# A change to a kernel

A Trainium2 kernel in raw Bass for eight cores. Each change is traced through the code before it is run; then its result is given, and at the end why.

## The inputs

From the reference program:

~~~python
kernel_name = 'mk_seq_preln_d1_jaxref_1024_931f25'
def setup_inputs(seed: int = 0):
    np.random.seed(seed)
    _w = jnp.asarray
    def _L0_attn_setup():
        import jax, jax.numpy as jnp
        import numpy as np
        from jax.scipy.linalg import solve_triangular
        B, T, D = (4, 8192, 1024)
        HEAD_DIM = 128
        CHUNK = 64
        key = jax.random.key(seed)
        ks = jax.random.split(key, 8)
        H = D // HEAD_DIM
        x = jax.random.normal(ks[0], (B, T, D), dtype=jnp.float32)
        W_write = jax.random.normal(ks[1], (D, D), dtype=jnp.float32) * 0.02
        W_gate = jax.random.normal(ks[2], (H, D), dtype=jnp.float32) * 0.02
        W_out = jax.random.normal(ks[3], (D, D), dtype=jnp.float32) * 0.02
        W_beta = jax.random.normal(ks[4], (H, D), dtype=jnp.float32) * 0.02
        W_alpha = jax.random.normal(ks[5], (H, D), dtype=jnp.float32) * 0.02
        u = jax.random.uniform(ks[6], (H,), dtype=jnp.float32)
        dt = jnp.exp(u * (jnp.log(jnp.float32(0.1)) - jnp.log(jnp.float32(0.001))) + jnp.log(jnp.float32(0.001)))
        dt_bias = dt + jnp.log(-jnp.expm1(-dt))
        A_log = jnp.log(jax.random.uniform(ks[7], (H,), dtype=jnp.float32, minval=0.001, maxval=16.0))
        return {'x': x, 'W_write': W_write, 'W_gate': W_gate, 'W_out': W_out, 'W_beta': W_beta, 'W_alpha': W_alpha, 'dt_bias': dt_bias, 'A_log': A_log}
    _L0_attn_in = _L0_attn_setup()
    def _L0_ffn_setup():
        import jax, jax.numpy as jnp
        import numpy as np
        NUM_EXPERTS = 4
        key = jax.random.key(seed)
        ks = jax.random.split(key, 8)
        B, L, H = (8, 2048, 1024)
        F = 4 * H
        s = 0.02
        x = jax.random.normal(ks[0], (B, L, H), dtype=jnp.float32)
        Wr = jax.random.normal(ks[1], (H, NUM_EXPERTS), dtype=jnp.float32) * s
        br = jnp.zeros((NUM_EXPERTS,), dtype=jnp.float32)
        We1 = jax.random.normal(ks[2], (NUM_EXPERTS, H, F), dtype=jnp.float32) * s
        be1 = jnp.zeros((NUM_EXPERTS, F), dtype=jnp.float32)
        We2 = jax.random.normal(ks[3], (NUM_EXPERTS, F, H), dtype=jnp.float32) * s
        be2 = jnp.zeros((NUM_EXPERTS, H), dtype=jnp.float32)
        return {'x': x, 'Wr': Wr, 'br': br, 'We1': We1, 'be1': be1, 'We2': We2, 'be2': be2}
    _L0_ffn_in = _L0_ffn_setup()
    _d = {
        "L0_attn_x": _L0_attn_in["x"],
        "L0_attn_W_write": _L0_attn_in["W_write"],
        "L0_attn_W_gate": _L0_attn_in["W_gate"],
        "L0_attn_W_out": _L0_attn_in["W_out"],
        "L0_attn_W_beta": _L0_attn_in["W_beta"],
        "L0_attn_W_alpha": _L0_attn_in["W_alpha"],
        "L0_attn_dt_bias": _L0_attn_in["dt_bias"],
        "L0_attn_A_log": _L0_attn_in["A_log"],
        "L0_ffn_Wr": _L0_ffn_in["Wr"],
        "L0_ffn_br": _L0_ffn_in["br"],
        "L0_ffn_We1": _L0_ffn_in["We1"],
        "L0_ffn_be1": _L0_ffn_in["be1"],
        "L0_ffn_We2": _L0_ffn_in["We2"],
        "L0_ffn_be2": _L0_ffn_in["be2"],
    }
    _x0 = _d["L0_attn_x"]
    _d["L0_attn_x"] = jax.random.normal(jax.random.fold_in(jax.random.key(seed), 1), (8, 2048, 1024), dtype=_x0.dtype)
    del _x0
    return _d
~~~

## The kernel

This version passes the check below. Parts that the changes do not touch are left out, as marked.

~~~python
from contextlib import ExitStack
import numpy as np
import concourse.bass as bass
import concourse.mybir as mybir
from concourse.bass_utils import run_bass_kernel_spmd
F32 = mybir.dt.float32
BF16 = mybir.dt.bfloat16
I32 = mybir.dt.int32
U16 = mybir.dt.uint16
AF = mybir.ActivationFunctionType
ALU = mybir.AluOpType
AX = mybir.AxisListType
D = 1024
H = 8
KC = 8
# ... lines 16 to 53 left out
def build_nc(T):
    NCH = T // 128
# ... lines 56 to 73 left out
    with ExitStack() as st:
        def sem(name):
            return st.enter_context(nc.semaphore(name))
        w1 = [st.enter_context(nc.sbuf_tensor("w1_%d" % i, [128, NE * 512], BF16)).ap() for i in range(8)]
# ... lines 78 to 84 stand in the diff
        pos = [0]
        def take(cols, dt=F32):
            a = pos[0]
            pos[0] = a + (cols * size[dt] + 3) // 4 * 4
            assert pos[0] <= ABYTES, pos[0]
            return views[dt][:, a // size[dt]: a // size[dt] + cols]
        def take3(a, b, dt=F32):
            return take(a * b, dt).rearrange("p (a b) -> p a b", a=a)
        identb = take(128, BF16)
# ... lines 94 to 99 left out
        h1T = take(NT * 512, BF16).rearrange("p (s f t) -> p s f t", s=NT, f=4)
        h1 = take3(2, 512, BF16)
        oh8 = take3(NT, 128, BF16)
        bes = take(1024, BF16)
        be2s, be1s = bes[0:8], bes[32:40, 0:512]
        b1c = take(2 * 4 * NT).rearrange("p (b f s) -> p b f s", b=2, f=4)
        yacc = take3(NT, 1024)
# ... lines 107 to 112 stand in the diff
        pre = take(2 * (NCH + 1) * 4).rearrange("p (a n e) -> p a n e", a=2, n=NCH + 1)
        cge = take3(4, NCH)
        padt, bast = take(4), take(4)
        slot = take3(NCH, 4)
        slt, slp = take(NCH), take(NCH)
        geb = take3(NCH, 20)
        sidf = take(NCH)
        rhs57 = take(NCH * 57, BF16).rearrange("p (n c s) -> p n c s", n=NCH, c=3)
# ... lines 121 to 126 left out
        upto, after, ones = take(128), take(128), take(128)
        masked = take(128, BF16)
# ... lines 129 to 133 left out
        xr = take3(2, 1040, BF16)
        xsh = take3(2, 1040, BF16)
        xre = take3(2, 1024)
        xT = take(2 * 1024, BF16).rearrange("p (b k i) -> p b k i", b=2, k=KC)
# ... lines 138 to 151 left out
        dtE = take3(H, 128)
        EM = take(H * 256).rearrange("p (h a i) -> p h a i", h=H, a=2)
        kk, qq, qe = take3(H, 128, BF16), take3(H, 128, BF16), take3(H, 128, BF16)
        ken, kdw = take3(2, 1024, BF16), take3(2, 1024, BF16)
        KQ = take(H * 256, BF16).rearrange("p (h a i) -> p h a i", h=H, a=2)
        qeT = take(2 * 1024, BF16).rearrange("p (b h i) -> p b h i", b=2, h=H)
# ... lines 158 to 164 stand in the diff
        Sb = take(2 * 1024, BF16).rearrange("p (b h i) -> p b h i", b=2, h=H)
        x2 = take(1024)
        x2n = take(1024, BF16)
        junk = take(1024, BF16)
        sb6 = take3(2, 6)
        q2, l2, nm2 = take(1), take(1), take(1)
# ... lines 171 to 177 stand in the diff
        pkb = [p.bitcast(BF16) for p in pk]
        filled = [sem("filled%d" % i) for i in range(8)]
        emptied = [sem("emptied%d" % i) for i in range(8)]
        unit = {}
        turns = [0] * 8
        step = {"all": 0}
        def place(ring, *name):
            b = step["all"] % 8
            step["all"] += 1
            unit[name] = (b, turns[b])
            turns[b] += 1
            return unit[name]
# ... lines 190 to 192 left out
        def is_out(*name):
            b, j = unit[name]
            return emptied[b], j + 1
# ... lines 196 to 207 left out
        a_xln, v_sta, v_nm2, a_x2n = sem("a_xln"), sem("v_sta"), sem("v_nm2"), sem("a_x2n")
        v_ln2, v_rt = sem("v_ln2"), sem("v_rt")
        v_oh, v_ei, v_op, v_idx, v_oh8 = sem("v_oh"), sem("v_ei"), sem("v_op"), sem("v_idx"), sem("v_oh8")
        a_set, a_rn, a_ln, a_gb, a_r2 = sem("a_set"), sem("a_rn"), sem("a_ln"), sem("a_gb"), sem("a_r2")
        a_ee = sem("a_ee")
        g_set, g_dec, g_sd, g_dt, g_kq, g_sb, g_xres = (sem("g_set"), sem("g_dec"), sem("g_sd"), sem("g_dt"), sem("g_kq"),
                                                 sem("g_sb"), sem("g_xres"))
        g_em, g_qe, g_ken, g_r1, g_kdw, g_sc = (sem("g_em"), sem("g_qe"), sem("g_ken"), sem("g_r1"),
# ... lines 216 to 218 left out
        def prog_sync(e):
# ... lines 220 to 225 left out
            e.dma_start(xr_d[0:1], Sb.rearrange("p b h i -> p (b h i)")[0:1, 0:1040].bitcast(U16)).then_inc(d_z, 16)
            for it in range(-2, NCH + 2):
# ... lines 228 to 240 left out
                if 2 <= c < NCH:
                    e.wait_ge(a_xln, c - 1)
                    e.dma_start(xb[:, c % 2], dr["x"][c * 128:(c + 1) * 128]).then_inc(d_x[c % 2], 16)
                if 0 <= o < NCH:
                    if o >= 2:
                        e.wait_ge(*is_out("OP", o - 2, 1))
                    e.dma_start(xre[:, o % 2], dr["x"][o * 128:(o + 1) * 128]).then_inc(d_re[o % 2], 16)
                if a < NCH:
                    e.wait_ge(a_xln, a + 1)
                    e.dma_start(xr_d[a * 128 + 1:a * 128 + 129], xr[:, a % 2].bitcast(U16)).then_inc(d_xr, 16)
# ... lines 251 to 260 left out
                if 0 <= o < NCH:
                    e.wait_ge(*is_out("OP", o, 0))
                    e.wait_ge(*is_out("OP", o, 1))
                    e.dma_start(x2_d[o * 128:(o + 1) * 128], x2).then_inc(d_x2, 16)
            e.wait_ge(v_idx, 1)
# ... lines 266 to 271 left out
        def kept(k):
            return 128 - 2 ** k if k >= 4 else 128
# ... lines 274 to 280 stand in the diff
                e.wait_ge(*is_out("Q", n, k - 1, g))
# ... lines 282 to 290 stand in the diff
                if 2 <= k:
                    e.wait_ge(*is_out("P", n, k - 1, g))
                rows = 96 if k == 6 else 128
                for i, h in enumerate(hs):
                    m = e.matmul(pk[b][:, i * 128:i * 128 + kept(k)], P(h)[0:rows], Q(h)[0:rows, 0:kept(k)],
                                 start=True, stop=True)
                m.then_inc(filled[b], 1)
            if k <= 5:
                b, j = place("n", "P", n, k, g)
                e.wait_ge(emptied[b], j)
# ... lines 301 to 317 stand in the diff
            for h in range(8):
                m = e.transpose(pkb[b][:, h * 128:(h + 1) * 128], src(h), identb)
            m.then_inc(filled[b], 1)
        def pe_state(e, name, n, g, lhs, rhs, lhs2=None, rhs2=None):
            b, j = place("s", name, n, g)
            e.wait_ge(emptied[b], j)
            for i in range(4):
                h = 4 * g + i
                m = e.matmul(pk[b][:, i * 128:(i + 1) * 128], lhs(h), rhs(h), start=True, stop=lhs2 is None)
                if lhs2 is not None:
                    m = e.matmul(pk[b][:, i * 128:(i + 1) * 128], lhs2(h), rhs2(h), start=False, stop=True)
            m.then_inc(filled[b], 1)
        def pe_wide(e, name, n, half, lhs, w):
            b, j = place("s", name, n, half)
            e.wait_ge(emptied[b], j)
            for k in range(KC):
                m = e.matmul(pk[b][:, :], lhs(k), w[k][:, half * 512:(half + 1) * 512],
                             start=(k == 0), stop=(k == KC - 1))
            m.then_inc(filled[b], 1)
        def pe_gram(e, n, hp):
            b, j = place("s", "GA", n, hp)
            e.wait_ge(emptied[b], j)
            for i in range(2):
                h = 2 * hp + i
# ... lines 342 to 347 stand in the diff
            for it in range(-2, NCH + 1):
                n, b_, d, a = it, it + 1, it - 1, it + 2
                okn, okb, okd, oka = 0 <= n < NCH, 0 <= b_ < NCH, 0 <= d < NCH, a < NCH
                dp, bp, ap = d % 2, b_ % 2, a % 2
# ... lines 352 to 362 stand in the diff
                    if b_ == 0:
                        e.wait_ge(d_c, 16 * 6)
                    e.wait_ge(g_dec, b_ + 1)
                    b, j = place("s", "DS", b_)
                    e.wait_ge(emptied[b], j)
                    e.matmul(pk[b][:, 0:8], upto, dcy[:, bp], start=True, stop=True)
                    e.matmul(pk[b][:, 8:16], after, dcy[:, bp], start=True, stop=True)
                    e.matmul(pk[b][:, 16:24], ones, dcy[:, bp], start=True, stop=True).then_inc(filled[b], 1)
# ... lines 371 to 389 stand in the diff
                    pe_state(e, "B", d, 0, lambda h: kdw[:, dp, h * 128:(h + 1) * 128], lambda h: uu[:, h])
# ... lines 391 to 424 stand in the diff
                    e.wait_ge(emptied[b], j)
# ... lines 426 to 439 stand in the diff
                    if d == 0:
# ... lines 441 to 456 stand in the diff
                if a == 1:
                    e.wait_ge(d_ww, 128)
                    pe_wide(e, "V", 0, 0, lambda k: xT[:, 0, k], ww)
                    pe_wide(e, "V", 0, 1, lambda k: xT[:, 0, k], ww)
# ... lines 461 to 467 stand in the diff
                    for hp in range(4):
# ... lines 469 to 475 stand in the diff
            pe_ffn(e, expert)
        def pe_expert(e, expert, s):
# ... lines 478 to 480 left out
        def pe_route(e):
            e.wait_ge(v_oh, 1)
            b, j = place("s", "RK", 0)
            e.wait_ge(emptied[b], j)
            e.matmul(pk[b][:, 0:64], beforeb, ohb.rearrange("p n e -> p (n e)"), start=True, stop=True)
            e.matmul(pk[b][:, 64:128], onesb, ohb.rearrange("p n e -> p (n e)"),
                     start=True, stop=True).then_inc(filled[b], 1)
# ... lines 488 to 493 left out
            e.wait_ge(emptied[b], j)
# ... lines 495 to 497 left out
            m.then_inc(filled[b], 1)
# ... lines 499 to 504 left out
        def pe_gathered(e, s):
            e.wait_ge(d_xg[s % NSTG], 16 * (s // NSTG + 1))
            b, j = place("f", "xs", s)
            e.wait_ge(emptied[b], j)
            for k in range(KC):
                m = e.transpose(pkb[b][:, k * 128:(k + 1) * 128], stage[:, s % NSTG, k * 128:(k + 1) * 128], identb)
            m.then_inc(filled[b], 1)
        def pe_ffn(e, expert):
            e.wait_ge(v_oh8, 1)
            for g in range(FG):
# ... lines 515 to 517 left out
                e.wait_ge(emptied[b], j)
# ... lines 519 to 521 left out
                m.then_inc(filled[b], 1)
                if g == 0:
                    pe_gathered(e, 0)
                for s in range(NT + 1):
                    if s < NT:
                        if g == 0:
                            if s + 1 < NT:
                                pe_gathered(e, s + 1)
                            e.wait_ge(*is_out("xs", s))
                        b, j = place("f", "h1", g, s)
                        e.wait_ge(emptied[b], j)
# ... lines 533 to 537 left out
                        m.then_inc(filled[b], 1)
                        give_back(e, first, x)
                    if s > 0:
                        t = s - 1
                        e.wait_ge(*is_out("h1", g, t))
                        b, j = place("f", "hT", g, t)
                        e.wait_ge(emptied[b], j)
# ... lines 545 to 547 left out
                        m.then_inc(filled[b], 1)
# ... lines 549 to 551 left out
                for s in range(NT):
                    e.wait_ge(*is_out("hT", g, s))
                    first = len(nc.allocations)
                    x = e.snap(expert[s].val).with_bounds(min_val=0, max_val=512 * (NE - 1))
                    for half in range(2):
                        hd = slice(half * 512, half * 512 + 512)
                        b, j = place("f", "y", g, s, half)
                        e.wait_ge(emptied[b], j)
# ... lines 560 to 564 left out
                        m.then_inc(filled[b], 1)
                    give_back(e, first, x)
        def act_out(e, dst, src, *name):
            b, j = unit[name]
            e.wait_ge(filled[b], j + 1)
            e.copy(dst, src(b)).then_inc(emptied[b], 1)
        def flat(b):
            return pk[b].rearrange("p (h i) -> p h i", i=128)
        def flatb(b):
            return pkb[b].rearrange("p (h i) -> p h i", i=128)
        def act_square(e, n, k):
# ... lines 576 to 582 stand in the diff
        def prog_scalar(e):
            e.wait_ge(d_up, 16)
            for it in range(-2, NCH + 2):
                n, b_, d, a = it, it + 1, it - 1, it + 2
                okn, okb, okd, oka = 0 <= n < NCH, 0 <= b_ < NCH, 0 <= d < NCH, a < NCH
                r = it - 2
# ... lines 589 to 599 stand in the diff
                    e.activation(ee[:, b_ % 3], pk[b][:, 0:24], AF.Exp).then_inc(emptied[b], 1)
                if oka:
# ... lines 602 to 605 left out
                    e.activation(xr[:, a % 2, 1024:1040].bitcast(F32), l9[:, a % 2, 0:8], AF.Exp, scale=-0.5,
                                 bias=up20).then_inc(a_rn, 1)
                if it == -2:
                    e.wait_ge(d_c, 16 * 6)
                    e.activation(nexpa, nexpa, AF.Exp).then_inc(a_set, 1)
# ... lines 611 to 631 stand in the diff
                    act_square(e, n, 4)
                if okb:
                    for hp in range(4 if b_ else 0):
                        e.wait_ge(*is_out("GA", b_ - 1, hp))
# ... lines 636 to 647 stand in the diff
                    e.drain()
# ... lines 649 to 654 stand in the diff
                        e.wait_ge(d_x2n, 16 * r)
                    e.activation(x2n, x2, AF.Identity, scale=st2[:, r % 2], bias=nm2).then_inc(a_x2n, 1)
                if oka:
# ... lines 658 to 660 left out
                if okn:
                    act_square(e, n, 6)
                if okb:
                    act_out(e, qeT[:, b_ % 2], flatb, "QE", b_)
                    act_out(e, Q0, flatb, "Q0", b_)
            e.wait_ge(v_idx, 1)
            act_out(e, xsT[:, :, 0:128], flatb, "xs", 0)
            for g in range(FG):
                for s in range(NT):
                    if g == 0 and s + 1 < NT:
                        act_out(e, xsT[:, :, (s + 1) * 128:(s + 2) * 128], flatb, "xs", s + 1)
                    b, j = unit["h1", g, s]
                    e.wait_ge(filled[b], j + 1)
                    e.copy(h1[:, s % 2], pk[b]).then_inc(emptied[b], 1)
        def dve_norm_sums(v, a):
            x = xb[:, a % 2]
            v.wait_ge(d_x[a % 2], 16 * (a // 2 + 1))
            for h in range(H):
                v.bn_stats(s6[:, h], x[:, h * 128:(h + 1) * 128])
        def dve_norm(v, a):
# ... lines 681 to 693 left out
            v.scalar_tensor_tensor(dmv, dsq, 64.0, s6[:, :, 2::3], ALU.mult, ALU.add)
            v.drain()
            v.tensor_reduce(q[:, 0:8], dmv, AX.X, ALU.add)
            v.drain()
            v.tensor_scalar(q[:, 0:8], q[:, 0:8], r2, 1e-24, ALU.mult, ALU.max).then_inc(v_q9, 1)
        def dve_shift(v, a):
            m, s = mv[:, a % 2], sta[:, a]
# ... lines 701 to 715 stand in the diff
            v.tensor_copy(dst, src(b)).then_inc(emptied[b], 1)
        def dve_gram(v, n, hp):
            b, j = unit["GA", n, hp]
            v.wait_ge(filled[b], j + 1)
            hs = slice(2 * hp, 2 * hp + 2)
            v.tensor_tensor(PA[:, n % 2, hs].rearrange("p h a i -> p (h a i)"), pk[b],
                            EM[:, hs].rearrange("p h a i -> p (h a i)"), ALU.mult).then_inc(emptied[b], 1)
        def dve_x2(v, d, half):
            b, j = unit["OP", d, half]
            v.wait_ge(filled[b], j + 1)
            hd = slice(half * 512, half * 512 + 512)
            v.tensor_tensor(x2[:, hd], pk[b], xre[:, d % 2, hd], ALU.add).then_inc(emptied[b], 1)
        def dve_v(v, a, half):
            b, j = unit["V", a, half]
            v.wait_ge(filled[b], j + 1)
            v.tensor_tensor(vt[:, a % 3, half * 512:(half + 1) * 512].rearrange("p (h i) -> p h i", i=128), flat(b),
                            col(gb[:, a % 2, 8 + 4 * half:12 + 4 * half]), ALU.mult).then_inc(emptied[b], 1)
        def dve_ln2(v, d):
# ... lines 734 to 738 left out
            v.tensor_scalar(q2, mv[:, 2 + d % 2, 1:2], 1e-5, None, ALU.add).then_inc(v_ln2, 1)
        def dve_dot(v, r, k):
            v.scalar_tensor_tensor(junk, x2, 1.0, wr[:, k], ALU.mult, ALU.mult, accum_out=lgr[:, k:k + 1])
            v.drain()
# ... lines 743 to 746 left out
        def dve_logits(v, r):
# ... lines 748 to 750 left out
            v.scalar_tensor_tensor(lg[:, r, 1:4], lgr[:, 5:8], q, br[:, 1:4], ALU.mult, ALU.subtract).then_inc(v_rt, 1)
        def dve_router_set(v):
            v.wait_ge(d_wr, 16)
            v.tensor_tensor(wr[:, 1:4], wr[:, 1:4], wr[:, 0:1].broadcast_to([128, 3, 1024]), ALU.subtract)
            v.tensor_tensor(br[:, 1:4], br[:, 1:4], br[:, 0:1].broadcast_to([128, 3]), ALU.subtract)
            v.memset(lg, 0.0)
            v.wait_ge(d_bl, 32)
# ... lines 758 to 764 stand in the diff
            v.drain()
        def prog_vector(v):
            dve_norm_sums(v, 0)
            dve_norm(v, 0)
            for it in range(-2, NCH + 2):
                n, b_, d, a = it, it + 1, it - 1, it + 2
                okn, okb, okd, oka = 0 <= n < NCH, 0 <= b_ < NCH, 0 <= d < NCH, a < NCH
                r = it - 2
# ... lines 773 to 789 stand in the diff
                        if g == 0:
                            v.wait_ge(g_sd, d + 1)
# ... lines 792 to 805 stand in the diff
                    if a == 0:
                        v.wait_ge(d_c, 16 * 6)
                        v.wait_ge(a_set, 1)
                        v.tensor_scalar(nexpa, nexpa, -1.0, None, ALU.mult)
                    v.wait_ge(filled[b], j + 1)
                    v.tensor_tensor(w, pk[b][:, 0:24], bias24, ALU.add).then_inc(emptied[b], 1)
# ... lines 812 to 826 stand in the diff
                    v.scalar_tensor_tensor(nsp[:, a % 2, 0:16], w[:, 0:16], 0.0, lnu[:, a % 2, 0:16],
# ... lines 828 to 833 stand in the diff
                        v.wait_ge(d_x2, 16 * d)
# ... lines 835 to 847 stand in the diff
                if oka and a:
# ... lines 849 to 851 left out
                    dve_v(v, 0, 1)
# ... lines 853 to 859 stand in the diff
            for g in range(FG):
                b, j = unit["B1", g]
                v.wait_ge(filled[b], j + 1)
                v.tensor_copy(b1c[:, g % 2].rearrange("p f s -> p (f s)"), pk[b][:, 0:4 * NT]).then_inc(emptied[b], 1)
                v.drain()
                for s in range(NT):
                    b, j = unit["hT", g, s]
                    v.wait_ge(filled[b], j + 1)
# ... lines 868 to 870 left out
                    m.then_inc(emptied[b], 1)
                for s in range(NT):
                    if g == 0 and s % 4 == 0:
                        v.wait_ge(d_yg[s // 4], 16 * min(4, NT - s))
                    for half in range(2):
                        b, j = unit["y", g, s, half]
                        hd = slice(half * 512, half * 512 + 512)
                        v.wait_ge(filled[b], j + 1)
                        v.tensor_tensor(yacc[:, s, hd], pk[b], yacc[:, s, hd], ALU.add).then_inc(emptied[b], 1)
# ... lines 880 to 885 stand in the diff
            v.drain()
# ... lines 887 to 899 left out
            v.wait_ge(filled[b], j + 1)
# ... lines 901 to 931 left out
            v.tensor_tensor(slot, pk[b][:, 0:64].rearrange("p (n e) -> p n e", e=4), pre[:, cur, 0:NCH],
                            ALU.add).then_inc(emptied[b], 1)
# ... lines 934 to 956 left out
            v.wait_ge(filled[b], j + 1)
            v.tensor_copy(eft.rearrange("p a s -> p (a s)"), pk[b][:, 0:57]).then_inc(emptied[b], 1)
# ... lines 959 to 962 left out
            v.tensor_copy(gidx, ide[:, 1]).then_inc(v_idx, 1)
            v.tensor_scalar(oh8[0:40], col(ide[0:40, 0]), cols[0:40, 1:2], None, ALU.is_equal).then_inc(v_oh8, 1)
            v.tensor_add(ide[:, 2], ide[:, 1], ide[:, 2])
            v.drain()
            v.tensor_copy(sidx, ide[:, 2]).then_inc(v_oh8, 1)
        def pool_by_head(e, dst, src, s):
            return e.tensor_tensor(dst.rearrange("p (h i) -> p h i", i=128) if len(dst.shape) == 2 else dst,
                                   src.rearrange("p (h i) -> p h i", i=128), col(s), ALU.mult)
# ... lines 971 to 983 left out
        def prog_gpsimd(e):
            e.memset(S, 0.0)
            e.memset(Sb.rearrange("p b h i -> p (b h i)"), 0.0).then_inc(g_set, 1)
            e.dma_start(identb, dr["c_ident"]).then_inc(d_id, 16)
            e.dma_start(masked, dr["c_masked"]).then_inc(d_id, 16)
# ... lines 989 to 993 left out
            for it in range(-2, NCH + 1):
                n, b_, d, a = it, it + 1, it - 1, it + 2
                okn, okb, okd = 0 <= n < NCH, 0 <= b_ < NCH, 0 <= d < NCH
                bp = b_ % 2
# ... lines 998 to 1003 left out
                if okb:
                    e.wait_ge(v_dec, b_ + 1)
                    e.tensor_mul(dcy[:, bp], nsp[:, bp, 16:24], nexpa).then_inc(g_dec, 1)
# ... lines 1007 to 1009 left out
                if okb:
                    e.wait_ge(g_dec, b_ + 1)
                    if b_:
                        e.wait_ge(g_em, b_)
                    e.tensor_tensor(dtE, upto[:, None].broadcast_to([128, H, 128]), col(dcy[:, bp]),
                                    ALU.mult).then_inc(g_dt, 1)
                    if b_ == 0:
                        for k in range(KC):
                            e.dma_start(wo[k], dr["woT"][k * 128:(k + 1) * 128]).then_inc(d_wo, 16)
                    e.wait_ge(*is_out("DS", b_))
                    e.wait_ge(d_sh[bp], 16 * (b_ // 2 + 1))
                    s = scl[:, bp]
                    x, xs = xr[:, bp], xsh[:, bp]
                    rn, rs = x[:, 1024:1040].bitcast(F32), xs[:, 1024:1040].bitcast(F32)
                    e.tensor_mul(s[:, 0:8], gb[:, bp, 8:16], rs)
                    e.tensor_mul(s[:, 8:16], gb[:, bp, 0:8], rn).then_inc(g_sc, 1)
                    e.wait_ge(g_sc, 2 * b_ + 1)
                    e.tensor_mul(s[:, 16:24], s[:, 8:16], ee[:, b_ % 3, 0:8])
                    e.tensor_mul(s[:, 24:32], s[:, 0:8], ee[:, b_ % 3, 0:8])
                    e.tensor_mul(s[:, 32:40], s[:, 0:8], ee[:, b_ % 3, 8:16]).then_inc(g_sc, 1)
# ... lines 1030 to 1035 stand in the diff
                    e.tensor_copy(Sb[:, d % 2], S).then_inc(g_sb, 1)
                    e.wait_ge(d_re[d % 2], 16 * (d // 2 + 1))
                    e.wait_ge(v_sta, d + 1)
# ... lines 1039 to 1050 stand in the diff
                                    ALU.add).then_inc(g_r1, 1)
                    pool_by_head(e, kdw[:, bp], xs[:, 0:1024], s[:, 32:40]).then_inc(g_kdw, 1)
            e.wait_ge(*is_full("OP", NCH - 1, 1))
# ... lines 1054 to 1058 left out
            e.wait_ge(v_idx, 1)
            for s in range(NT):
                if s >= NSTG:
                    e.wait_ge(*is_full("xs", s - NSTG))
# ... lines 1063 to 1069 left out
            for s in range(NT - NSTG, NT):
                if s == 15:
                    e.wait_ge(*is_full("xs", NT - 1))
# ... lines 1073 to 1079 left out
            e.wait_ge(v_oh8, 2)
            for s in range(NT):
                e.wait_ge(*is_out("y", FG - 1, s, 0))
                e.wait_ge(*is_out("y", FG - 1, s, 1))
# ... lines 1084 to 1115 left out
~~~

## The check

Each version is built for the chip and then run in the instruction-level simulator with its race detector on. The run must end, and the outputs must be finite and agree with the reference within bounds. A version can fail by a data race, a semaphore race, a deadlock, NaN or inf, wrong values, a read of memory that it has not written, or a refusal by the build. The simulator fills memory that was never written with NaN and refuses most reads of bytes that still belong to an earlier tile.

## Change 1, to the kernel above

~~~diff
--- before.py
+++ after.py
@@ -78,7 +78,7 @@
         w2 = [st.enter_context(nc.sbuf_tensor("w2_%d" % i, [128, NE * 512], BF16)).ap() for i in range(8)]
         ww = [w2[k // 2][:, k % 2 * 1024:k % 2 * 1024 + 1024] for k in range(8)]
         wo = [w2[4 + k // 2][:, k % 2 * 1024:k % 2 * 1024 + 1024] for k in range(8)]
-        ABYTES = 147200 - 416
+        ABYTES = 147264
         arena = st.enter_context(nc.sbuf_tensor("arena", [128, ABYTES // 4], F32)).ap()
         views = {F32: arena, BF16: arena.bitcast(BF16), I32: arena.bitcast(I32)}
         size = {F32: 4, BF16: 2, I32: 4}
@@ -107,6 +107,7 @@
         stage = yacc.rearrange("p s d -> p (s d)").bitcast(BF16)[:, 30 * 1024: 38 * 1024].rearrange(
             "p (s d) -> p s d", s=NSTG)
         pos[0] = base
+        onesb = take(128, BF16)
         mx, eq = take(NCH), take3(NCH, 4)
         ohf, ohb = take3(NCH, 4), take3(NCH, 4, BF16)
         anyp = take3(2, NCH)
@@ -158,7 +159,7 @@
         PA = take(2 * H * 256, BF16).rearrange("p (b h a i) -> p b h a i", b=2, h=H, a=2)
         Q0, R1 = take3(H, 128, BF16), take3(H, 128, BF16)
         Pk = take(2 * 1024, BF16).rearrange("p (b h i) -> p b h i", b=2, h=H)
-        Qk = take(2 * 1024, BF16).rearrange("p (b h i) -> p b h i", b=2, h=H)
+        Qk = take(3 * 1024, BF16).rearrange("p (b h i) -> p b h i", b=3, h=H)
         Rk = take(2 * 1024, BF16).rearrange("p (b h i) -> p b h i", b=2, h=H)
         WT, uu, oT = take3(H, 128, BF16), take3(H, 128, BF16), take3(H, 128, BF16)
         S, Sd = take3(H, 128), take3(H, 128)
@@ -171,7 +172,7 @@
         st2 = take3(2, 1)
         lgr = take(8)
         iota = take(128)
-        beforeb, onesb = take(128, BF16), take(128, BF16)
+        beforeb = take(128, BF16)
         be_f = take(160)
         be_h, be_l = take(160, BF16), take(160, BF16)
         pk = [st.enter_context(nc.psum_tensor("bank%d" % i, [128, 512], F32)).ap() for i in range(8)]
@@ -274,7 +275,7 @@
         def pe_square(e, n, k, g):
             p = (k - 1) % 2
             hs = range(4 * g, 4 * g + 4)
-            w, low = kept(k - 1), 128 - kept(k - 1)
+            w = kept(k - 1)
             if k == 1:
                 e.wait_ge(*is_out("Q0", n))
             else:
@@ -282,9 +283,7 @@
             def P(h):
                 return PA[:, n % 2, h, 0] if k == 1 else Pk[:, p, h]
             def Q(h):
-                return Q0[:, h] if k == 1 else Qk[:, p, h]
-            def R(h):
-                return R1[:, h] if k == 2 else Rk[:, n % 2, h]
+                return Q0[:, h] if k == 1 else Qk[:, (k - 1) % 3, h]
             if k <= 6:
                 b, j = place("n", "Q", n, k, g)
                 e.wait_ge(emptied[b], j)
@@ -301,17 +300,22 @@
                 for i, h in enumerate(hs):
                     m = e.matmul(pk[b][0:w, i * 128:(i + 1) * 128], Q(h)[:, 0:w], P(h), start=True, stop=True)
                 m.then_inc(filled[b], 1)
-            if k >= 2:
-                if k == 2:
-                    e.wait_ge(g_r1, n + 1)
-                else:
-                    e.wait_ge(*is_out("R", n, k - 1, g))
-                b, j = place("n", "R", n, k, g)
-                e.wait_ge(emptied[b], j)
-                for i, h in enumerate(hs):
-                    m = e.matmul(pk[b][0:w, i * 128 + low:(i + 1) * 128], Q(h)[:, 0:w], R(h)[:, low:],
-                                 start=True, stop=True)
-                m.then_inc(filled[b], 1)
+        def pe_inverse(e, n, k, g):
+            w, low = kept(k - 1), 128 - kept(k - 1)
+            def R(h):
+                return R1[:, h] if k == 2 else Rk[:, n % 2, h]
+            e.wait_ge(*is_out("Q", n, k - 1, g))
+            if k == 2:
+                e.wait_ge(g_r1, n + 1)
+            else:
+                e.wait_ge(*is_out("R", n, k - 1, g))
+            b, j = place("n", "R", n, k, g)
+            e.wait_ge(emptied[b], j)
+            for i in range(4):
+                h = 4 * g + i
+                m = e.matmul(pk[b][0:w, i * 128 + low:(i + 1) * 128], Qk[:, (k - 1) % 3, h, 0:w], R(h)[:, low:],
+                             start=True, stop=True)
+            m.then_inc(filled[b], 1)
         def pe_transposes(e, name, n, src):
             b, j = place("s", name, n)
             e.wait_ge(emptied[b], j)
@@ -342,6 +346,12 @@
                 m = e.matmul(pk[b][:, i * 256:(i + 1) * 256], KQ[:, h, 0], KQ[:, h].rearrange("p a i -> p (a i)"),
                              start=True, stop=True)
             m.then_inc(filled[b], 1)
+        def pe_decay(e, n, g):
+            b, j = place("s", "E", n, g)
+            e.wait_ge(emptied[b], j)
+            e.matmul(pk[b][:, :], after, dtE[:, 4 * g:4 * g + 4].rearrange("p h i -> p (h i)"), start=True, stop=False)
+            e.matmul(flat(b), identb, masked[:, None].broadcast_to([128, 4, 128]),
+                     start=False, stop=True).then_inc(filled[b], 1)
         def prog_tensor(e):
             e.wait_ge(g_set, 1)
             e.wait_ge(d_id, 48)
@@ -352,11 +362,8 @@
                 if okn:
                     pe_square(e, n, 1, 0)
                 if okd:
-                    e.wait_ge(g_ken, d + 1)
-                    e.wait_ge(*is_out("R", d, 7, 0))
-                    pe_state(e, "WT", d, 0, lambda h: ken[:, dp, h * 128:(h + 1) * 128], lambda h: Rk[:, dp, h])
-                    e.wait_ge(*is_out("R", d, 7, 1))
-                    pe_state(e, "WT", d, 1, lambda h: ken[:, dp, h * 128:(h + 1) * 128], lambda h: Rk[:, dp, h])
+                    pe_inverse(e, d, 7, 0)
+                    pe_inverse(e, d, 7, 1)
                 if okn:
                     pe_square(e, n, 1, 1)
                 if okb:
@@ -371,19 +378,38 @@
                 if okn:
                     pe_square(e, n, 2, 0)
                 if okd:
+                    e.wait_ge(g_ken, d + 1)
+                    e.wait_ge(*is_out("R", d, 7, 0))
+                    pe_state(e, "WT", d, 0, lambda h: ken[:, dp, h * 128:(h + 1) * 128], lambda h: Rk[:, dp, h])
+                    e.wait_ge(*is_out("R", d, 7, 1))
+                    pe_state(e, "WT", d, 1, lambda h: ken[:, dp, h * 128:(h + 1) * 128], lambda h: Rk[:, dp, h])
+                if okn:
+                    pe_square(e, n, 2, 1)
+                if okn:
+                    pe_square(e, n, 3, 0)
+                    pe_inverse(e, n, 2, 0)
+                if okd:
                     e.wait_ge(*is_out("WT", d, 0))
                     if d:
                         e.wait_ge(g_sb, d)
                     pe_state(e, "U", d, 0, lambda h: Rk[:, dp, h], lambda h: vt[:, d % 3, h * 128:(h + 1) * 128],
                              lambda h: WT[:, h], lambda h: Sb[:, 1 - dp, h])
                 if okn:
-                    pe_square(e, n, 2, 1)
+                    pe_square(e, n, 3, 1)
+                    pe_inverse(e, n, 2, 1)
                 if okd:
                     e.wait_ge(*is_out("WT", d, 1))
                     pe_state(e, "U", d, 1, lambda h: Rk[:, dp, h], lambda h: vt[:, d % 3, h * 128:(h + 1) * 128],
                              lambda h: WT[:, h], lambda h: Sb[:, 1 - dp, h])
-                if okn:
-                    pe_square(e, n, 3, 0)
+                if oka:
+                    e.wait_ge(a_xln, a + 1)
+                    pe_transposes(e, "xT", a, lambda h: xr[:, ap, h * 128:(h + 1) * 128])
+                if okn:
+                    pe_square(e, n, 4, 0)
+                    pe_inverse(e, n, 3, 0)
+                if okb:
+                    e.wait_ge(g_dt, b_ + 1)
+                    pe_decay(e, b_, 0)
                 if okd:
                     e.wait_ge(g_kdw, d + 1)
                     e.wait_ge(*is_out("U", d, 0))
@@ -391,34 +417,10 @@
                     e.wait_ge(*is_out("U", d, 1))
                     pe_state(e, "B", d, 1, lambda h: kdw[:, dp, h * 128:(h + 1) * 128], lambda h: uu[:, h])
                 if okn:
-                    pe_square(e, n, 3, 1)
-                if okd:
-                    e.wait_ge(*is_out("QE", d))
-                    pe_state(e, "OT", d, 0, lambda h: Sb[:, 1 - dp, h], lambda h: qeT[:, dp, h],
-                             lambda h: uu[:, h], lambda h: PA[:, dp, h, 1])
-                if oka:
-                    e.wait_ge(a_xln, a + 1)
-                    pe_transposes(e, "xT", a, lambda h: xr[:, ap, h * 128:(h + 1) * 128])
-                if okn:
-                    pe_square(e, n, 4, 0)
-                if okb:
-                    e.wait_ge(g_dt, b_ + 1)
-                    b, j = place("s", "E", b_, 0)
-                    e.wait_ge(emptied[b], j)
-                    e.matmul(pk[b][:, :], after, dtE[:, 0:4].rearrange("p h i -> p (h i)"), start=True, stop=False)
-                    e.matmul(flat(b), identb, masked[:, None].broadcast_to([128, 4, 128]),
-                             start=False, stop=True).then_inc(filled[b], 1)
-                if okd:
-                    pe_state(e, "OT", d, 1, lambda h: Sb[:, 1 - dp, h], lambda h: qeT[:, dp, h],
-                             lambda h: uu[:, h], lambda h: PA[:, dp, h, 1])
-                if okn:
                     pe_square(e, n, 4, 1)
-                if okb:
-                    b, j = place("s", "E", b_, 1)
-                    e.wait_ge(emptied[b], j)
-                    e.matmul(pk[b][:, :], after, dtE[:, 4:8].rearrange("p h i -> p (h i)"), start=True, stop=False)
-                    e.matmul(flat(b), identb, masked[:, None].broadcast_to([128, 4, 128]),
-                             start=False, stop=True).then_inc(filled[b], 1)
+                    pe_inverse(e, n, 3, 1)
+                if okb:
+                    pe_decay(e, b_, 1)
                 if oka:
                     e.wait_ge(*is_out("xT", a))
                     b, j = place("s", "G", a)
@@ -426,14 +428,31 @@
                     for k in range(KC):
                         m = e.matmul(pk[b][:, 0:24], xT[:, ap, k], wg[:, k], start=(k == 0), stop=(k == KC - 1))
                     m.then_inc(filled[b], 1)
+                if okd:
+                    e.wait_ge(*is_out("QE", d))
+                    pe_state(e, "OT", d, 0, lambda h: Sb[:, 1 - dp, h], lambda h: qeT[:, dp, h],
+                             lambda h: uu[:, h], lambda h: PA[:, dp, h, 1])
                 if okn:
                     pe_square(e, n, 5, 0)
+                    pe_inverse(e, n, 4, 0)
                 if okb:
                     e.wait_ge(g_kq, b_ + 1)
                     pe_transposes(e, "K", b_, lambda h: kk[:, h])
                     pe_transposes(e, "QT", b_, lambda h: qq[:, h])
                 if okn:
                     pe_square(e, n, 5, 1)
+                    pe_inverse(e, n, 4, 1)
+                if okd:
+                    pe_state(e, "OT", d, 1, lambda h: Sb[:, 1 - dp, h], lambda h: qeT[:, dp, h],
+                             lambda h: uu[:, h], lambda h: PA[:, dp, h, 1])
+                if okn:
+                    pe_square(e, n, 6, 0)
+                    pe_inverse(e, n, 5, 0)
+                if okb:
+                    e.wait_ge(*is_out("K", b_))
+                    e.wait_ge(*is_out("QT", b_))
+                    pe_gram(e, b_, 0)
+                    pe_gram(e, b_, 1)
                 if okd:
                     e.wait_ge(*is_out("OT", d, 0))
                     e.wait_ge(*is_out("OT", d, 1))
@@ -441,16 +460,8 @@
                         e.wait_ge(d_wo, 128)
                     pe_wide(e, "OP", d, 0, lambda k: oT[:, k], wo)
                 if okn:
-                    pe_square(e, n, 6, 0)
-                if okb:
-                    e.wait_ge(*is_out("K", b_))
-                    e.wait_ge(*is_out("QT", b_))
-                    pe_gram(e, b_, 0)
-                    pe_gram(e, b_, 1)
-                if okd:
-                    pe_wide(e, "OP", d, 1, lambda k: oT[:, k], wo)
-                if okn:
                     pe_square(e, n, 6, 1)
+                    pe_inverse(e, n, 5, 1)
                 if okb:
                     pe_gram(e, b_, 2)
                     pe_gram(e, b_, 3)
@@ -461,7 +472,9 @@
                 if oka and a:
                     pe_wide(e, "V", a, 0, lambda k: xT[:, ap, k], ww)
                 if okn:
-                    pe_square(e, n, 7, 0)
+                    pe_inverse(e, n, 6, 0)
+                if okd:
+                    pe_wide(e, "OP", d, 1, lambda k: oT[:, k], wo)
                 if okb:
                     e.wait_ge(g_qe, b_ + 1)
                     pe_transposes(e, "QE", b_, lambda h: qe[:, h])
@@ -469,7 +482,7 @@
                         e.wait_ge(*is_out("GA", b_, hp))
                     pe_transposes(e, "Q0", b_, lambda h: PA[:, bp, h, 0])
                 if okn:
-                    pe_square(e, n, 7, 1)
+                    pe_inverse(e, n, 6, 1)
                 if oka and a:
                     pe_wide(e, "V", a, 1, lambda k: xT[:, ap, k], ww)
             expert = pe_route(e)
@@ -576,7 +589,7 @@
             for g in range(2):
                 hs = slice(4 * g, 4 * g + 4)
                 if k <= 6:
-                    act_out(e, Qk[:, k % 2, hs, 0:kept(k)], lambda b: flat(b)[:, :, 0:kept(k)], "Q", n, k, g)
+                    act_out(e, Qk[:, k % 3, hs, 0:kept(k)], lambda b: flat(b)[:, :, 0:kept(k)], "Q", n, k, g)
                 if k <= 5:
                     rows = 96 if k == 5 else 128
                     act_out(e, Pk[0:rows, k % 2, hs], lambda b: flat(b)[0:rows], "P", n, k, g)
@@ -589,11 +602,6 @@
                 okr = 0 <= r < NCH
                 if okn:
                     act_square(e, n, 1)
-                if okd:
-                    for g in range(2):
-                        b, j = unit["WT", d, g]
-                        e.wait_ge(filled[b], j + 1)
-                        e.mul(WT[:, 4 * g:4 * g + 4], flat(b), -1.0).then_inc(emptied[b], 1)
                 if okb:
                     b, j = unit["DS", b_]
                     e.wait_ge(filled[b], j + 1)
@@ -611,21 +619,24 @@
                 if okn:
                     act_square(e, n, 2)
                 if okd:
-                    act_out(e, uu[:, 0:4], flat, "U", d, 0)
-                    act_out(e, uu[:, 4:8], flat, "U", d, 1)
+                    for g in range(2):
+                        b, j = unit["WT", d, g]
+                        e.wait_ge(filled[b], j + 1)
+                        e.mul(WT[:, 4 * g:4 * g + 4], flat(b), -1.0).then_inc(emptied[b], 1)
                 if oka:
                     e.wait_ge(v_sta, a + 1)
                     e.activation(xr[:, a % 2, 0:1024], xb[:, a % 2], AF.Identity, scale=sta[:, a, 0:1],
                                  bias=sta[:, a, 2:3]).then_inc(a_xln, 1)
                 if okn:
                     act_square(e, n, 3)
+                if okd:
+                    act_out(e, uu[:, 0:4], flat, "U", d, 0)
+                    act_out(e, uu[:, 4:8], flat, "U", d, 1)
                 if okr:
                     e.wait_ge(v_ln2, r + 1)
                     e.activation(l2, q2, AF.Ln)
                     e.drain()
                     e.activation(st2[:, r % 2], l2, AF.Exp, scale=-0.5).then_inc(a_r2, 1)
-                if okd:
-                    act_out(e, oT[:, 0:4], flat, "OT", d, 0)
                 if oka:
                     act_out(e, xT[:, a % 2], flatb, "xT", a)
                 if okn:
@@ -636,12 +647,12 @@
                     b, j = unit["E", b_, 0]
                     e.wait_ge(filled[b], j + 1)
                     e.activation(EM[:, 0:4, 1], flat(b), AF.Exp).then_inc(emptied[b], 1)
-                if okd:
-                    act_out(e, oT[:, 4:8], flat, "OT", d, 1)
                 if okb:
                     b, j = unit["E", b_, 1]
                     e.wait_ge(filled[b], j + 1)
                     e.activation(EM[:, 4:8, 1], flat(b), AF.Exp).then_inc(emptied[b], 1)
+                if okd:
+                    act_out(e, oT[:, 0:4], flat, "OT", d, 0)
                 if oka:
                     e.wait_ge(v_z, a + 1)
                     e.activation(ex[:, a % 2], ex[:, a % 2], AF.Exp, scale=-1.0)
@@ -649,6 +660,8 @@
                     e.activation(lnu[:, a % 2], ex[:, a % 2], AF.Ln, bias=1.0).then_inc(a_ln, 1)
                 if okn:
                     act_square(e, n, 5)
+                if okd:
+                    act_out(e, oT[:, 4:8], flat, "OT", d, 1)
                 if okr:
                     e.wait_ge(v_nm2, r + 1)
                     if r:
@@ -701,15 +714,14 @@
             v.wait_ge(a_rn, a + 1)
             v.tensor_scalar(s[:, 1:2], s[:, 0:1], 1.0, None, ALU.add)
             v.tensor_scalar(s[:, 2:3], m[:, 0:1], s[:, 0:1], -1.0, ALU.mult, ALU.mult).then_inc(v_sta, 1)
-        def dve_r(v, n, k):
-            for g in range(2):
-                hs = slice(4 * g, 4 * g + 4)
-                b, j = unit["R", n, k, g]
-                v.wait_ge(filled[b], j + 1)
-                w, low = kept(k - 1), 128 - kept(k - 1)
-                prev = R1[:, hs] if k == 2 else Rk[:, n % 2, hs]
-                v.tensor_tensor(Rk[0:w, n % 2, hs, low:], flat(b)[0:w, :, low:], prev[0:w, :, low:],
-                                ALU.add).then_inc(emptied[b], 1)
+        def dve_r(v, n, k, g):
+            hs = slice(4 * g, 4 * g + 4)
+            b, j = unit["R", n, k, g]
+            v.wait_ge(filled[b], j + 1)
+            w, low = kept(k - 1), 128 - kept(k - 1)
+            prev = R1[:, hs] if k == 2 else Rk[:, n % 2, hs]
+            v.tensor_tensor(Rk[0:w, n % 2, hs, low:], flat(b)[0:w, :, low:], prev[0:w, :, low:],
+                            ALU.add).then_inc(emptied[b], 1)
         def dve_out(v, dst, src, *name):
             b, j = unit[name]
             v.wait_ge(filled[b], j + 1)
@@ -758,7 +770,6 @@
             v.tensor_copy(be_h, be_f)
             v.wait_ge(d_rc, 32)
             v.tensor_scalar(beforeb, iota, cols[:, 0:1], None, ALU.is_gt)
-            v.memset(onesb, 1.0)
             v.drain()
             v.tensor_reduce(csum[:, 1:4], wr[:, 1:4], AX.X, ALU.add)
             v.tensor_tensor(be_l, be_f, be_h, ALU.subtract).then_inc(v_be, 1)
@@ -773,17 +784,23 @@
                 okr = 0 <= r < NCH
                 if it == 1:
                     dve_router_set(v)
+                if okd:
+                    dve_r(v, d, 7, 0)
+                    dve_r(v, d, 7, 1)
                 if okr:
-                    v.drain()
                     dve_ln2(v, r)
-                if okn:
-                    dve_r(v, n, 2)
                 if oka:
                     dve_shift(v, a)
                 if okr:
                     dve_dot(v, r, 1)
-                if okn:
-                    dve_r(v, n, 3)
+                    dve_dot(v, r, 2)
+                if okn:
+                    dve_r(v, n, 2, 0)
+                    dve_r(v, n, 2, 1)
+                if a + 1 < NCH:
+                    dve_norm_sums(v, a + 1)
+                if okn:
+                    dve_r(v, n, 3, 0)
                 if okd:
                     for g in range(2):
                         b, j = unit["B", d, g]
@@ -792,14 +809,8 @@
                         v.wait_ge(filled[b], j + 1)
                         v.tensor_tensor(S[:, 4 * g:4 * g + 4], flat(b), Sd[:, 4 * g:4 * g + 4],
                                         ALU.add).then_inc(emptied[b], 1)
-                if a + 1 < NCH:
-                    dve_norm_sums(v, a + 1)
-                if okr:
-                    dve_dot(v, r, 2)
-                if okn:
-                    dve_r(v, n, 4)
-                if okr:
-                    dve_dot(v, r, 3)
+                if okn:
+                    dve_r(v, n, 3, 1)
                 if oka:
                     b, j = unit["G", a]
                     w = w32[:, a % 2]
@@ -812,15 +823,18 @@
                     v.drain()
                     v.scalar_tensor_tensor(ex[:, a % 2], w, -1.0, w, ALU.mult, ALU.max).then_inc(v_z, 1)
                 if okr:
+                    dve_dot(v, r, 3)
                     dve_shift2(v, r)
                     dve_logits(v, r)
                 if a + 1 < NCH:
                     dve_norm(v, a + 1)
                 if okn:
-                    dve_r(v, n, 5)
+                    dve_r(v, n, 4, 0)
                 if okb:
                     dve_out(v, KQ[:, :, 0], flatb, "K", b_)
                     dve_out(v, KQ[:, :, 1], flatb, "QT", b_)
+                if okn:
+                    dve_r(v, n, 4, 1)
                 if oka:
                     w = w32[:, a % 2]
                     v.wait_ge(a_ln, a + 1)
@@ -828,6 +842,12 @@
                                            ALU.min, ALU.subtract).then_inc(v_g, 1)
                     v.scalar_tensor_tensor(nsp[:, a % 2, 16:24], w[:, 16:24], 0.0, lnu[:, a % 2, 16:24],
                                            ALU.max, ALU.add).then_inc(v_dec, 1)
+                if okn:
+                    dve_r(v, n, 5, 0)
+                if okb:
+                    v.wait_ge(g_em, b_ + 1)
+                    dve_gram(v, b_, 0)
+                    dve_gram(v, b_, 1)
                 if okd:
                     v.wait_ge(g_xres, d + 1)
                     if d:
@@ -835,13 +855,7 @@
                         v.wait_ge(a_x2n, d)
                     dve_x2(v, d, 0)
                 if okn:
-                    dve_r(v, n, 6)
-                if okb:
-                    v.wait_ge(g_em, b_ + 1)
-                    dve_gram(v, b_, 0)
-                    dve_gram(v, b_, 1)
-                if okd:
-                    dve_x2(v, d, 1)
+                    dve_r(v, n, 5, 1)
                 if okb:
                     dve_gram(v, b_, 2)
                     dve_gram(v, b_, 3)
@@ -853,7 +867,11 @@
                 if oka and a:
                     dve_v(v, a, 0)
                 if okn:
-                    dve_r(v, n, 7)
+                    dve_r(v, n, 6, 0)
+                if okd:
+                    dve_x2(v, d, 1)
+                if okn:
+                    dve_r(v, n, 6, 1)
                 if oka and a:
                     dve_v(v, a, 1)
             dve_route(v)
@@ -880,6 +898,7 @@
         def dve_route(v):
             v.wait_ge(g_sb, NCH)
             v.drain()
+            v.memset(onesb, 1.0)
             v.tensor_reduce(mx, lg, AX.X, ALU.min)
             v.drain()
             v.tensor_tensor(eq, lg, col(mx, 4), ALU.is_le)
@@ -1030,6 +1049,13 @@
                     pool_by_head(e, kk, xs[:, 0:1024], s[:, 0:8])
                     pool_by_head(e, qq, x[:, 0:1024], s[:, 8:16]).then_inc(g_kq, 1)
                     e.wait_ge(g_sc, 2 * b_ + 2)
+                if okb:
+                    e.wait_ge(*is_out("E", b_, 0))
+                    e.wait_ge(*is_out("E", b_, 1))
+                    e.tensor_tensor(EM[:, :, 0], identb[:, None].broadcast_to([128, H, 128]), EM[:, :, 1],
+                                    ALU.subtract).then_inc(g_em, 1)
+                    pool_by_head(e, qe, x[:, 0:1024], s[:, 16:24]).then_inc(g_qe, 1)
+                    pool_by_head(e, ken[:, bp], xs[:, 0:1024], s[:, 24:32]).then_inc(g_ken, 1)
                 if okd:
                     e.wait_ge(*is_out("B", d, 0))
                     e.wait_ge(*is_out("B", d, 1))
@@ -1039,12 +1065,6 @@
                     e.tensor_scalar(xre[:, d % 2], xre[:, d % 2], sta[:, d, 1:2], sta[:, d, 2:3],
                                     ALU.mult, ALU.add).then_inc(g_xres, 1)
                 if okb:
-                    e.wait_ge(*is_out("E", b_, 0))
-                    e.wait_ge(*is_out("E", b_, 1))
-                    e.tensor_tensor(EM[:, :, 0], identb[:, None].broadcast_to([128, H, 128]), EM[:, :, 1],
-                                    ALU.subtract).then_inc(g_em, 1)
-                    pool_by_head(e, qe, x[:, 0:1024], s[:, 16:24]).then_inc(g_qe, 1)
-                    pool_by_head(e, ken[:, bp], xs[:, 0:1024], s[:, 24:32]).then_inc(g_ken, 1)
                     for hp in range(4):
                         e.wait_ge(*is_out("GA", b_, hp))
                     e.tensor_tensor(R1, PA[:, bp, :, 0], identb[:, None].broadcast_to([128, H, 128]),
~~~

### Trace

1. The hunks in order.
- `ABYTES` goes from 146784 to 147264.
- `onesb` moves from the tail to the overlay at `base`.
- `Qk` grows from two slots to three, adding 2048 bytes per partition.
- `pe_square` loses its R part, which becomes `pe_inverse`, reading `Qk[:, (k - 1) % 3]`.
- `pe_decay` wraps the E matmuls.
- The PE order changes: inverse 7 of a chunk moves to the next iteration (as `d`), the other inverses trail the squares, and WT, U, B, OT and OP move later.
- `act_square` writes `k % 3`. ACT moves WT, U and OT.
- `dve_r` works on one group. DVE is reordered, and the `v.drain()` before `dve_ln2` goes.
- `onesb`'s memset moves to `dve_route`.
- Pool does EM, qe and ken before the `d` block.

2. Are the Q slots overwritten too soon? Q1..Q6 use slots 1,2,0,1,2,0.
- Slot 1 is rewritten by Q4. Its last reader is inverse 2, and `pe_inverse(e, n, 2, 0)` stands before `pe_square(e, n, 4, 0)`; group 1 likewise.
- Q5 replaces Q2, read by inverse 3, issued before square 5 in both groups.
- Q6 replaces Q3. Inverse 4 group 1 follows square 5 group 1 and precedes square 6 group 1.
- Across chunks, Q3 of n replaces Q6 of d, read by `pe_inverse(e, d, 7, g)`, which precedes square 3.

ACT writes only after `filled` of the later square, and the Trainium skill states that matmuls complete in program order. The slots hold.

3. Widths: inverse 7 has `kept(6)` = 64, so `w` = 64 and `low` = 64. It reads `Qk[:, 0, h, 0:64]`, exactly what `act_square` wrote for k = 6. `w` and `low` are unchanged from the old code, so the operands stay legal.

4. `Rk[n%2]` and `R1`.
- WT and U of d read `Rk[dp]` after `is_out("R", d, 7, g)`.
- `dve_r(n, 2, g)` overwrites the slot of n-2, whose last U was issued an iteration earlier; its `filled` comes later on PE.
- `R1` is rewritten by Pool after all four GA outs of b_, which DVE gives after `dve_r(v, n, 2, 1)`.

Each `dve_r` read of its predecessor's Rk is carried through PE: `is_out("R", n, k - 1, g)`, then `filled`, then the DVE wait.

5. Pool's move: b_ and d have equal parity, so `ken[:, bp]` is what WT(d) reads. Pool now waits only for E0 and E1. On PE both WT groups precede both `pe_decay` calls, so E's completion implies WT's. `qe` was last read by the previous QE transpose, also earlier on PE. `kdw` keeps its B wait. `PA[dp, h, 1]` is read by OT groups 0 and 1, both before `pe_gram(e, b_, 0)`; `dve_gram` writes after GA is filled.

6. Can the eight-bank rotation deadlock? Numbering a middle trip gives:
- 0 Q1.0, 1 P1.0, 2–3 R7, 4–5 Q/P1.1, 6 DS, 7–8 Q/P2.0, 9–10 WT, 11–12 Q/P2.1
- 13–14 Q/P3.0, 15 R2.0, 16 U0, 17–18 Q/P3.1, 19 R2.1, 20 U1, 21 xT
- 22–23 Q/P4.0, 24 R3.0, 25 E0, 26–27 B, 28–29 Q/P4.1, 30 R3.1, 31 E1, 32 G, 33 OT0
- 34–35 Q/P5.0, 36 R4.0, 37 K, 38 QT, 39–40 Q/P5.1, 41 R4.1, 42 OT1, 43 Q6.0, 44 R5.0
- 45–46 GA, 47 OP0, 48 Q6.1, 49 R5.1, 50–51 GA, 52 V0, 53 R6.0, 54 OP1, 55 QE, 56 Q0, 57 R6.1, 58 V1

Fill i needs i-8 emptied.
- Fill 17 needs WT0. ACT drains Q2 and P2 (7, 8, 11, 12), then WT, all filled before.
- Fill 21 needs Q3.0, which ACT takes after `v_sta`; DVE reaches that after R7 and `dve_ln2`.
- Fill 28 needs U1, taken before xT and square 4.
- Fill 34 needs B0, which DVE takes after R3.0 under `g_sd`.
- Fill 51 needs Q6.0, after `x2n`; its `v_nm2` comes from `dve_shift2`, earlier on DVE.
- Fill 55 needs OP0. `dve_x2` waits for `g_xres`, which needs B and E only, and for `a_x2n`, before square 6 on ACT.

DVE's order R3.0, B, R3.1, G, R4.0, K, QT, R4.1, R5.0, GA, OP0, R5.1, GA, V0, R6.0, OP1, R6.1, V1 follows the fills. No cycle appears. Each bank's semaphore pair strictly alternates, so the turns cannot mix.

7. `onesb`: written in `dve_route` after `v.wait_ge(g_sb, NCH)` and a drain, with another drain before the next use. The RK matmul waits for `v_oh`. The overlay already began at `base` with `mx`, written under the same guard. What the 256-byte shift reaches at the overlay's far end depends on lines left out.

8. Space: w1 and w2 take 16 × 4096 = 65536 bytes if `NE` is 4; with 147264 that is 212800, against about 212992 usable. The tail grows by 2048 − 256 = 1792 while `ABYTES` grows by 480. Hidden `take` calls prevent a total, so the assert stays unresolved.

9. The removed `v.drain()`. Old code ran it before `dve_ln2(v, r)`, which takes the statistics of `x2`. `x2` is written by DVE one iteration earlier: `v.tensor_tensor(x2[:, hd], pk[b], xre[:, d % 2, hd], ALU.add)`. What replaces the drain? In a middle trip, `dve_x2(v, d, 1)` is followed by `dve_r(v, n, 6, 1)`, whose `emptied` is awaited by PE's inverse 7 group 1. DVE awaits that `filled` in `dve_r(v, d, 7, 1)` before `dve_ln2`. That closes trips 2 to NCH: even at it = NCH, n of the previous trip was NCH-1.

10. The last trip, it = NCH+1: r = NCH-1, so `okr` holds; d = NCH, so `okd` is false and both `dve_r(v, d, 7, g)` calls vanish. n, b_ and a are out of range too. In trip NCH, after `dve_x2(v, d, 0)`, the R5, gram, V and R6 blocks are all skipped, so `dve_x2(v, NCH - 1, 1)` is the last printed DVE instruction. The next is the body of `dve_ln2`, reading the `x2` just written. No semaphore or drain lies between in the printed lines.

The Trainium skill's Vector page says the pipeline flush does not make a same-engine read-after-write safe and shows a following op reading a stale tail. Elsewhere this kernel puts a drain between such pairs, as between `w` and `ex`. The head of `dve_ln2` is left out; a wait or drain there would be the only cover.

11. The other DVE moves: `dve_dot(v, r, 2)` follows dot 1, which drains after its accumulation. Dot 3 still precedes `dve_x2`, so `x2` is not overwritten early.

12. Weighing: slots, Pool hazards and bank rotation hold. The final-trip read of `x2` after its own engine's write is unordered on every schedule by the printed code. A space refusal is possible but cannot be summed. Forecast: the race detector reports DVE's write and read of `x2` in the closing trip.

Verdict before the run: it fails with a data race (chance of passing: 27 in 100).

### Result

The version failed with a data race.

~~~text
RaceCondition: Single-core race (core 0)
READ(arena) without proper synchronization with prior op WRITE(arena) which is DVE instruction #893, but this READ is only synchronized with DVE instructions through #891.
Prior Instruction I-19780 : DVE TensorTensor out=[dt.float32@arena_set+34222:[[36816, 128], [1, 512]]] in=[dt.float32@bank6_set:[[512, 128], [1, 512]], dt.float32@arena_set+10089:[[36816, 128], [1, 512]]] op=AluOpType.add  update:S[emptied6]++1
Current Instruction I-19783 : DVE BNStats out=[dt.float32@arena_set+36270:[[36816, 128], [1, 6]]] in=[dt.float32@arena_set+34222:[[36816, 128], [1, 512]]] 
~~~

## Trying a fix

Steps 9 and 10 of the trace found this fault. The prior TensorTensor, DVE instruction #893, is `dve_x2(v, NCH - 1, 1)` writing the second half of `x2` at arena offset 34222, and it updates `emptied6`; the current BNStats in `dve_ln2` reads those 512 columns while synchronized only through #891. The deleted `v.drain()` set it off; restoring it orders every trip.

~~~diff
--- before.py
+++ after.py
@@ -789,4 +789,5 @@
                     dve_r(v, d, 7, 1)
                 if okr:
+                    v.drain()
                     dve_ln2(v, r)
                 if oka:
~~~

The drain stands between the last `dve_x2` write and the statistics read, in the closing trip as in all others, so the reported pair is ordered. It adds no semaphore count and no bytes, and it waits only for DVE instructions already issued, so it cannot close a cycle. The build already accepted the space total. The remaining risk is a second race later in the program, such as in the overlay shifted by `onesb`, that this one hid. Chance of passing: 83 in 100.

The patched version failed with a data race.

~~~text
RaceCondition: Single-core race (core 0)
WRITE(arena) without proper synchronization with prior op READ(arena) which is DVE instruction #961, but this WRITE is only synchronized with DVE instructions through #959.
Prior Instruction I-19909 : DVE TensorCopy out=[dt.int32@arena_set+147:[[36816, 128], [1, 19]]] in=[dt.float32@arena_set+2686:[[36816, 128], [1, 19]]]  update:S[v_oh8]++1
Current Instruction I-22797 : ACT TensorCopy out=[dt.bfloat16@arena_set+512:[[73632, 128], [2432, 8], [1, 128]]] in=[dt.bfloat16@bank3_set:[[1024, 128], [1, 1024]]]  update:S[emptied3]++1
~~~

### A second try, on top of the first

The first fault is gone: its cause and patch were right, and a second fault that it hid now shows. DVE #961, `v.tensor_copy(sidx, ide[:, 2])`, reads float32 words 2686 to 2704. The ACT copy writes `xsT[:, :, 0:128]`; its row 2 begins at bf16 element 512 + 2 * 2432 = 5376, which is word 2688. Moving `onesb` to `base` pushed the overlay up by 256 bytes, 64 words; previously this read ended at word 2640, between row 1's end, 1536, and 2688. `pe_ffn` waits for `v_oh8` at 1, given by the `oh8` instruction before the `tensor_add` and the copy, so ACT's `filled` wait carries order only through #959. ACT's `xs` copies must follow the second increment. Waiting for 2 in `pe_ffn` covers every `xs` copy and keeps `onesb` where the change put it.

~~~diff
--- before.py
+++ after.py
@@ -524,5 +524,5 @@
             m.then_inc(filled[b], 1)
         def pe_ffn(e, expert):
-            e.wait_ge(v_oh8, 1)
+            e.wait_ge(v_oh8, 2)
             for g in range(FG):
                 e.wait_ge(d_w1, 128 * (g + 1))
~~~

The count of 2 comes from the `sidx` copy itself, and it reaches ACT through the `xs` transposes and `filled`, so the write follows both late users of `ide[:, 2]`. DVE waits for no engine between the two increments, so no deadlock arises, and Pool already waits for 2. No bytes are added. The remaining risk is another overlap from the shifted overlay, or from the moved tail under `stage`, whose left-out lines cannot be checked. Chance of passing: 82 in 100.

The patched version passed the check.

The passing run confirms both orderings together in the simulator; the patched version was not run on a chip. The patch cures the second fault and gives up the overlap of the first `B1` matmuls with the last index copy. The first try's "writing the second half of `x2`" is false: with `sb6` at 36270, offset 34222 is `x2[:, 0:512]`, the half 0 add. The 64-word shift of `ide` rests on left-out lines.

## Why change 1 failed

A Vector read of what the same engine wrote needs a semaphore wait or a drain between them. The passing kernel had the drain in every trip that runs `dve_ln2`. The Trainium skill says that a drain waits until the engine is fully idle.

On a chip the harm is unclear. The skill's Vector page says the automatic pipeline flush does not make a same-engine read-after-write safe, yet measured that one intervening Vector instruction removed the stale read, and here the half 1 add probably stands between (not run).

The second fault follows another rule: where two buffers share bytes, the writer of the new one must be ordered after the last reader of the old one. A count raised by an earlier instruction does not cover a later read. Before the change the two ranges of this pair likely did not meet, so the lower count was enough.

The trace in hindsight. The forecast was right, for the real cause of the first failure. Step 10 decided it, with step 9 limiting the fault to the closing trip. The message names half 0; step 10 named half 1 as the last instruction and left the half read open. Step 6's statement that `g_xres` needs B and E only is false: Pool also waits for the DS outcome, for `d_re` and for `v_sta` before it. No deadlock came of that.

Step 10 rested on the left-out head of `dve_ln2`; the message shows nothing ordering the read there. Step 8's space doubt is settled: the build ran, with a row of 36816 words, which is 147264 bytes. Step 7 left open what the shift of the overlay reaches at its far end. The second message shows a collision inside `xsT`, at `ide`, that the first race had hidden, and the patched version passed once the transposes waited for the second count of `v_oh8`.

To carry over. When a change to a software-pipelined loop removes a drain because later blocks now order the same pair, run the last trip with its guards false and check that one of those blocks still executes between the engine's write and its own read. When it also shifts an overlay, check the last reader of each shifted buffer against the first write of the buffer that shares its bytes.
